# A change to a kernel

A Trainium2 kernel in raw Bass. Each change is traced through the code before it is run; then its result is given, and at the end why.

## The inputs

From the reference program:

~~~python
kernel_name = 'mk_xattn_seq_d4_seqx_r4_04d732'
~~~

The reference program's inputs, by name, type and shape:

~~~text
x: float32 [2, 512, 512]
ctx_2048: float32 [2, 1024, 512]
mask_Bx1xSxS2_ff0: float32 [2, 1, 512, 1024]
mask_BxS2_ik0: int32 [2, 1024]
L0_xattn_w_q: float32 [512, 512]
L0_xattn_w_k: float32 [512, 512]
L0_xattn_w_v: float32 [512, 512]
L0_xattn_w_o: float32 [512, 512]
L0_xattn_alpha: float32 []
L1_xattn_Wq: float32 [512, 512]
L1_xattn_bq: float32 [512]
L1_xattn_Wk: float32 [512, 128]
L1_xattn_bk: float32 [128]
L1_xattn_Wv: float32 [512, 128]
L1_xattn_bv: float32 [128]
L1_xattn_Wo: float32 [512, 512]
L1_xattn_bo: float32 [512]
L1_xattn_gamma: float32 [512]
L1_xattn_beta: float32 [512]
L2_xattn_ln1_scale: float32 [512]
L2_xattn_ln1_offset: float32 [512]
L2_xattn_wq1: float32 [512, 2048]
L2_xattn_bq1: float32 [2048]
L2_xattn_wk1: float32 [512, 2048]
L2_xattn_bk1: float32 [2048]
L2_xattn_wv1: float32 [512, 2048]
L2_xattn_bv1: float32 [2048]
L2_xattn_wo1: float32 [2048, 512]
L2_xattn_bo1: float32 [512]
L2_xattn_bias_k1: float32 [1, 1, 16, 128]
L2_xattn_bias_v1: float32 [1, 1, 16, 128]
L2_xattn_ln2_scale: float32 [512]
L2_xattn_ln2_offset: float32 [512]
L2_xattn_wq2: float32 [512, 2048]
L2_xattn_bq2: float32 [2048]
L2_xattn_wk2: float32 [512, 2048]
L2_xattn_bk2: float32 [2048]
L2_xattn_wv2: float32 [512, 2048]
L2_xattn_bv2: float32 [2048]
L2_xattn_wo2: float32 [2048, 512]
L2_xattn_bo2: float32 [512]
L2_xattn_bias_k2: float32 [1, 1, 16, 128]
L2_xattn_bias_v2: float32 [1, 1, 16, 128]
L2_xattn_ln_mlp_scale: float32 [512]
L2_xattn_ln_mlp_offset: float32 [512]
L2_xattn_w_fc1: float32 [512, 2048]
L2_xattn_b_fc1: float32 [2048]
L2_xattn_w_fc2: float32 [2048, 512]
L2_xattn_b_fc2: float32 [512]
L3_xattn_q_w: float32 [512, 512]
L3_xattn_q_b: float32 [512]
L3_xattn_kv_w: float32 [512, 1024]
L3_xattn_kv_b: float32 [1024]
L3_xattn_out_w: float32 [512, 512]
L3_xattn_out_b: float32 [512]
L3_xattn_postnorm_w: float32 [512]
L3_xattn_mlp_w1: float32 [512, 2048]
L3_xattn_mlp_b1: float32 [2048]
L3_xattn_mlp_w2: float32 [2048, 512]
L3_xattn_mlp_b2: float32 [512]
~~~

## The kernel

This version passes the check below. Parts that the changes do not touch are left out, as marked.

~~~python
from contextlib import ExitStack
import numpy as np
import concourse.bass as bass
from concourse import mybir
F32 = mybir.dt.float32
F32R = mybir.dt.float32r
I32 = mybir.dt.int32
ACT = mybir.ActivationFunctionType
ALU = mybir.AluOpType
AX = mybir.AxisListType
P = 128
B = 2
NQ = 512
NK = 1024
D = 512
KC = D // P
LT = NQ // P
ST = NK // P
F = 2048
# ... lines 20 to 25 left out
class Slots:
    def __init__(self, sem, name, slots, jobs, mixed=False):
        self.slots, self.jobs, self.mixed = slots, jobs, mixed
        self.full = sem(name + "_full")
        self.free = [sem(f"{name}_free{s}") for s in range(slots)] if mixed else [sem(name + "_free")]
        self.per = [len(range(s, jobs, slots)) for s in range(slots)]
    def credit(self, eng):
        for f in self.free:
            eng.sem_inc(f, 1 if self.mixed else self.slots)
        eng.sem_inc(self.full, self.jobs)
    def _wait(self, eng, g, counts):
        for s in sorted({s for s, _ in counts}):
            per_pass = self.per[s] if self.mixed else self.jobs
            eng.wait_ge(self.free[s], g * per_pass + max(v for c, v in counts if c == s))
    def _free(self, n):
        s = n % self.slots
        if self.mixed:
            return s, n // self.slots + 1
        before = n - self.slots
        if before < 0 and self.jobs % self.slots:
            before = (self.per[s] - 1) * self.slots + s - self.jobs
        return 0, before + 1 + self.slots
    def _done(self, n):
        return (n % self.slots, n // self.slots + 2) if self.mixed else (0, n + 1 + self.slots)
    def wait_free(self, eng, g, n, done=()):
        self._wait(eng, g, [self._free(n)] + [self._done(m) for m in done])
    def wait_done(self, eng, g, *done):
        self._wait(eng, g, [self._done(m) for m in done])
    def wait_full(self, eng, g, n):
        eng.wait_ge(self.full, g * self.jobs + (self.jobs + n + 1))
    def wait_full_before(self, eng, g, n):
        eng.wait_ge(self.full, g * self.jobs + (n + 1))
    def freed(self, n):
        return self.free[n % self.slots] if self.mixed else self.free[0]
def build(nc, t, out):
    ctx = ExitStack()
    sems = {}
    def sem(name):
        if name not in sems:
            sems[name] = ctx.enter_context(nc.semaphore(name))
        return sems[name]
    with ctx:
        uid = [0]
        def sb(stack, name, shape, dt=F32):
            uid[0] += 1
            return stack.enter_context(nc.sbuf_tensor(f"{name}_{uid[0]}", shape, dt))
        class Pair:
            def __init__(self, stack, name, shape):
                self.h = sb(stack, name + "_hi", shape, F32R)
                self.l = sb(stack, name + "_lo", shape, F32R)
            def __getitem__(self, key):
                return self.h[key], self.l[key]
        class View:
            def __init__(self, hi, lo):
                self.h, self.l = hi, lo
# ... lines 81 to 86 left out
        def as_f32(ap):
            return ap.bitcast(F32)
        ps = ctx.enter_context(nc.psum_tensor("ps", [P, 8, 512], F32))
        S_BANK, T_BANK, R_BANK = 0, 4, 6
        ident = sb(ctx, "ident", [P, P])
        X = sb(ctx, "X", [P, LT, D])
        XT = Pair(ctx, "XT", [P, KC, NQ])
# ... lines 94 to 97 left out
        zero_col = sb(ctx, "zero_col", [P, 1])
# ... lines 99 to 137 left out
        cols = sb(ctx, "cols", [P, n_vt * P])
# ... lines 139 to 149 left out
        def barrier(eng, s, b):
            apart(eng)
            eng.drain().then_inc(stage_done, 1)
# ... lines 153 to 157 left out
        stages = []
        def add(sp, pool, pe, act, dve):
# ... lines 160 to 172 stand in the diff
                return b * Turn.turns[self.halves] + self.nth
            def pe(self, pe, b):
                b = self.round_of(b)
# ... lines 176 to 205 stand in the diff
        s_ctx = [sem(f"ctx_loaded{h}") for h in range(2)]
        turn_x = Turn(X, XT)
        turn_c = Turn(ctx_nat, CT, halves=2)
        bar = new_barrier(3)
        def load_sp(sp, b):
            sp.dma_start(X[:, :, :], t["x"][b, :, :].rearrange("(r p) d -> p r d", p=P)).then_inc(s_x, 16)
# ... lines 212 to 270 left out
        def l0_sp(sp, b, s=bar):
# ... lines 272 to 345 left out
        def l0_act(act, b, s=bar):
            def split(n, dst, m):
# ... lines 348 to 417 left out
        def narrow(tag, acc, dh, rep, keys, scale, c_bq, c_bk, c_bv, w_q, w_k, w_v, w_o, bo, row_mask):
# ... lines 419 to 537 left out
            rz_done, att_hi, att_done = (sem(tag + x) for x in ("_rz_done", "_att_hi", "_att_done"))
# ... lines 539 to 549 left out
                a32_done, zb_done = sem(tag + "_a32_done"), sem(tag + "_zb_done")
# ... lines 551 to 797 left out
            def act_(act, b):
# ... lines 799 to 802 left out
                with act.Fori(0, C) as c:
                    g = b * C + c
                    for x in plan:
# ... lines 806 to 853 left out
                        elif x[0] == "oz":
# ... lines 855 to 861 left out
                            act.activation(att.h[:, grp, :], a32[:, :], ACT.Identity,
                                           bias=cols[:, bass.ds(c * groups + (c_bv + grp), 1)]).then_inc(att_hi, 1)
                barrier(act, done, b)
            def dve_(dve, b):
# ... lines 866 to 879 left out
                with dve.Fori(0, C) as c:
                    g = b * C + c
                    for x in plan:
# ... lines 883 to 914 left out
                        elif x[0] == "add" and x[1] % ZG:
                            t_ = x[1]
                            for j in range(4):
                                tile.wait_done(dve, g, 4 * t_ + j)
                                if t_ % ZG == 1:
                                    if j == 0:
                                        dve.wait_ge(z_done, g * (T // ZG) + (t_ // ZG + 1))
                                    first = pt[:, (t_ - 1) % 4, j, :]
                                else:
                                    dve.wait_ge(added, g * 3 * T + (16 + adds_before(t_) - 7 + j))
                                    first = zt[:, j, :]
# ... lines 926 to 962 left out
        def grouped():
# ... lines 964 to 975 left out
            first = ExitStack()
# ... lines 977 to 980 left out
            turned = sb(own, tag + "_turned", [P, 2, ST, NQ])
# ... lines 982 to 993 left out
            brow = sb(own, tag + "_bo", [P, D])
# ... lines 995 to 998 left out
            loaded = {k: sem(f"{tag}_loaded_{k}") for k in ("kv", "q", "o", "b", "m")}
            split = {k: sem(f"{tag}_split_{k}") for k in ("kv", "q", "o")}
# ... lines 1001 to 1004 left out
            e_done = sem(tag + "_exp_done")
# ... lines 1006 to 1014 stand in the diff
            ring_in = {q: [] for q in range(STEPS + TAIL)}
            ring_jobs = [("q", 0)]
            for c in range(C + 1):
# ... lines 1018 to 1022 left out
                for at_, x in todo:
                    ring_jobs.append(x)
                    ring_in[c * 32 + at_].append(x)
            ring_at, n_ring = {x: n for n, x in enumerate(ring_jobs)}, len(ring_jobs)
            def upto(eng, s, n):
                if n > 0:
# ... lines 1029 to 1035 stand in the diff
            def ring_wait(eng, b, x):
                eng.wait_ge(ring_full, b * n_ring + ring_at[x] + 1)
            def sp_(sp, b):
                sp.dma_start(raw_k[:, :, :], w_k.rearrange("(k p) n -> p k n", p=P)).then_inc(loaded["kv"], 16)
                sp.dma_start(raw_v[:, :, :], w_v.rearrange("(k p) n -> p k n", p=P)).then_inc(loaded["kv"], 16)
                for c in range(C):
                    g = b * C + c
                    upto(sp, split["q"], g)
                    sp.dma_start(raw_q[:, :, :], w_q.rearrange("(k p) (c n) -> c p k n", p=P, n=P)[c, :, :, :]
                                 ).then_inc(loaded["q"], 16)
                    if c == 0:
                        sp.dma_start(mask[:, :, :], t["mask_Bx1xSxS2_ff0"][b, 0, :, :].rearrange("(r p) s -> p r s", p=P)
                                     ).then_inc(loaded["m"], 16)
                        sp.dma_start(brow[:, :], t["L1_xattn_bo"].unsqueeze(0).broadcast_to([P, D])
                                     ).then_inc(loaded["b"], 16)
                    upto(sp, split["o"], g)
                    sp.dma_start(raw_o[:, :], w_o.rearrange("(c p) n -> c p n", p=P)[c, :, :]).then_inc(loaded["o"], 16)
# ... lines 1053 to 1139 left out
            def pe_(pe, b):
# ... lines 1141 to 1154 left out
                for q in range(STEPS + TAIL):
# ... lines 1156 to 1201 left out
                    if q % 32 in (16, 17, 18) and c + 1 < C:
                        if q % 32 == 16:
                            pe.wait_ge(split["q"], b * C + c + 2)
                            ring_turn(pe, b, ("q", c + 1))
                        pe_q(pe, b, c + 1, (q % 32 - 16,))
                    for x in ring_in[q]:
# ... lines 1208 to 1212 left out
                        if x[0] == "rzb":
                            pe.wait_ge(rzx_done, g + 1)
                            for lt in range(LT):
                                i = pe.transpose(ring[:, lt * P:(lt + 1) * P], rzx[:, lt, :], ident[:, :])
# ... lines 1217 to 1219 left out
                                i = pe.matmul(ring[32 * p_:32 * p_ + 32, :], fold[:, :], parts[:, p_, :],
                                              start=True, stop=True, skip_group_check=True)
# ... lines 1222 to 1228 stand in the diff
                barrier(pe, done, b)
            def act_q(act, b, c):
                ring_wait(act, b, ("q", c))
                act.activation(qd.h[:, :], ring, ACT.Identity, bias=bq_s[:, c:c + 1]).then_inc(kq_hi, 1)
            def act_(act, b):
                for h in range(2):
                    act.wait_ge(pre_full, b * 6 + h + 1)
                    act.activation(kd.h[:, h * 512:(h + 1) * 512], ps[:, h, :], ACT.Identity,
                                   bias=cols[:, c_bk:c_bk + 1]).then_inc(kq_hi, 1)
                act_q(act, b, 0)
                for h in range(2):
                    act.wait_ge(pre_full, b * 6 + h + 3)
                    act.activation(vt[:, h * 512:(h + 1) * 512], ps[:, 2 + h, :], ACT.Copy).then_inc(v_done, 1)
# ... lines 1242 to 1247 left out
                for q in range(STEPS + TAIL):
                    c = q // 32
                    k = q - LAG_E
                    if 0 <= k < STEPS:
# ... lines 1252 to 1254 left out
                        act.activation(units[:, k % U, :], units[:, k % U, :], ACT.Exp, bias=nmx[:, k % U:k % U + 1],
                                       scale=-1.0, accum_out=z[:, k // 32 % 2, lt, u:u + 1]).then_inc(e_done, 1)
                    k = q - LAG_T
                    if 0 <= k < STEPS:
# ... lines 1259 to 1262 left out
                        act.activation(turned[:, hd % 2, 0:4, k % 4 * P:(k % 4 + 1) * P],
                                       ps[:, T_BANK, :].rearrange("p (v n) -> p v n", v=4),
                                       ACT.Copy).then_inc(t_free[0], 1)
                    if q >= LAG_PV + 6 and (q - LAG_PV - 6) % 8 == 0 and (q - LAG_PV - 6) // 8 < C * 4:
# ... lines 1267 to 1270 left out
                        act.activation(parts[:, pair % 4, :], ps[:, O_BANK, :], ACT.Copy).then_inc(o_free, 1)
                    for x in ring_in[q]:
                        if x[0] == "q":
                            act_q(act, b, x[1])
                        elif x[0] == "rzb":
# ... lines 1276 to 1282 stand in the diff
            def dve_q(dve, b, c):
                dve.wait_ge(kq_hi, b * KQ + c + 3)
                dve.scalar_tensor_tensor(out=qd.l[:, :], in0=ring, scalar=bq_s[:, c:c + 1], in1=as_f32(qd.h[:, :]),
                                         op0=ALU.add, op1=ALU.subtract).then_inc(kq_done, 1)
            def dve_(dve, b):
                for h in range(2):
                    dve.wait_ge(kq_hi, b * KQ + h + 1)
                    dve.scalar_tensor_tensor(out=kd.l[:, h * 512:(h + 1) * 512], in0=ps[:, h, :],
                                             scalar=cols[:, c_bk:c_bk + 1], in1=as_f32(kd.h[:, h * 512:(h + 1) * 512]),
                                             op0=ALU.add, op1=ALU.subtract).then_inc(kq_done, 1)
                dve_q(dve, b, 0)
                dve.wait_ge(loaded["m"], b * 16 + 16)
                for lt in range(LT):
                    dve.tensor_scalar(mask[:, lt, :], mask[:, lt, :], -1.0e38, None, ALU.max)
                dve.wait_ge(loaded["b"], b * 16 + 16)
                for lt in range(LT):
                    dve.tensor_tensor(X[:, lt, :], X[:, lt, :], brow[:, :], ALU.add)
                dve.drain()
                for q in range(STEPS + TAIL):
# ... lines 1302 to 1312 left out
                    if 0 <= k < STEPS:
                        n = b * STEPS + k
                        hd = k // 4
                        upto(dve, pv_done, 2 * (b * C * HEADS + hd - 2) + 2)
                        dve.wait_ge(t_full[1], n + 1)
                        dve.tensor_copy(turned[:, hd % 2, 4:8, k % 4 * P:(k % 4 + 1) * P],
                                        ps[:, T_BANK + 1, :].rearrange("p (v n) -> p v n", v=4)).then_inc(t_free[1], 1)
                    if c and q % 32 == 2:
                        dve.wait_ge(e_done, b * STEPS + c * 32)
                        upto(dve, rzx_done, b * C + c - 1)
                        dve.reciprocal(rz[:, :, :], z[:, (c - 1) % 2, :, :]).then_inc(rz_done, 1)
                    for x in ring_in[q]:
# ... lines 1325 to 1331 stand in the diff
                            dve.wait_ge(att_hi, g + 1)
                            dve.scalar_tensor_tensor(out=att.l[:, :], in0=a32[:, :],
                                                     scalar=cols[:, c_bv + x[1]:c_bv + x[1] + 1],
                                                     in1=as_f32(att.h[:, :]), op0=ALU.add,
                                                     op1=ALU.subtract).then_inc(att_done, 1)
                        elif x[0] == "o":
                            ring_wait(dve, b, x)
                            dve.tensor_tensor(X[:, x[2], :], ring, X[:, x[2], :], ALU.add).then_inc(o_added, 1)
                barrier(dve, done, b)
            add(sp_, pool_, pe_, act_, dve_)
            own.close()
        def wide(i_):
            tag, nth = "w", int(i_) - 1
            own = ExitStack()
            H, C = 16, 8
            SC = float(1.0 / np.sqrt(np.float32(P)))
            W = {"k": t["L2_xattn_wk" + i_], "q": t["L2_xattn_wq" + i_], "v": t["L2_xattn_wv" + i_],
# ... lines 1349 to 1404 left out
            t_full, t_hi, t_free = (sem(tag + n) for n in ("_turn_full", "_turn_hi", "_turn_free"))
            s_full, s_free = sem(tag + "_score_full"), sem(tag + "_score_free")
# ... lines 1407 to 1414 stand in the diff
            done = new_barrier()
# ... lines 1416 to 1421 stand in the diff
                if key[0] in "xo":
                    eng.wait_ge(xo_done, r * n_xo + xo_of[c, key] + 1)
# ... lines 1424 to 1433 left out
            def view(name):
                if name == "o":
                    return W["o"].rearrange("(c k p) n -> c p k n", p=P, k=2)
                return W[name].rearrange("(k p) (c n) -> c p k n", p=P, n=256)
            def raw_of(i, name):
                return raw[:, i % 2, :].rearrange("p (k n) -> p k n", k=2 if name == "o" else KC)
            def sp_(sp, b):
                r = b * 2 + nth
                sp.wait_ge(row_clear, r + 1)
                sp.dma_start(row[0:1, :], t["L2_xattn_bo" + i_].unsqueeze(0)).then_inc(row_loaded, 16)
# ... lines 1444 to 1451 stand in the diff
                                                     t["L2_xattn_bias_v" + i_].rearrange("a b (c h) k -> (a b c) (h k)", h=2))):
                                sp.dma_start(vrow[:, n, :], src[c, :].unsqueeze(0).broadcast_to([P, 256])
                                             ).then_inc(rows_loaded, 16)
                barrier(sp, done, b)
            def pool_(pool, b):
                r = b * 2 + nth
                pool.memset(row[:, :], 0.0).then_inc(row_clear, 1)
                pool.wait_ge(row_loaded, r * 16 + 16)
# ... lines 1460 to 1466 stand in the diff
                            else:
                                wait_full(pool, r, c - 1, {"k": ("k", 1, 1), "q": ("q", 1), "v": ("v", 3)}[name])
                        hi, lo = w[name][:, :, :]
# ... lines 1470 to 1476 stand in the diff
                        pool.tensor_tensor(raw_of(i, name), raw_of(i, name),
                                           cols[:, c_xv + 2 * c:c_xv + 2 * c + 2].unsqueeze(2).broadcast_to([P, 2, D]),
                                           ALU.mult)
# ... lines 1480 to 1486 stand in the diff
                barrier(pool, done, b)
            def pe_(pe, b):
                r = b * 2 + nth
                pe.wait_ge(xk_done, r + 1)
                for c, *x in steps:
# ... lines 1492 to 1494 left out
                        wait_bank(pe, r, c, x)
# ... lines 1496 to 1509 stand in the diff
                        i.then_inc(full[work[c, x][0]], 1)
                    elif x[0] == "x":
# ... lines 1512 to 1518 left out
                                          start=False, stop=True, skip_group_check=True)
# ... lines 1520 to 1526 stand in the diff
                                        CT[:, k, (2 * x[1] + q) * P:(2 * x[1] + q + 1) * P], w["v"][:, k, :],
                                        k == 0 and q == 0, k == KC - 1)
                        i.then_inc(full[work[c, x][0]], 1)
                    elif x[0] == "s":
# ... lines 1531 to 1535 left out
                        upto(pe, s_free, r * n_s + sn - 1)
# ... lines 1537 to 1561 left out
                    elif x[0] == "o":
                        _, u, lt = x
# ... lines 1564 to 1570 stand in the diff
                pe.matmul(ps[:, T_BANK, :], ones[:, :], row_p.h[:, :], start=True, stop=False)
                pe.matmul(ps[:, T_BANK, :], ones[:, :], row_p.l[:, :], start=False, stop=True)
# ... lines 1573 to 1577 left out
            def act_(act, b):
                r = b * 2 + nth
                for c, *x in steps:
                    x = tuple(x)
                    g = r * C + c
                    if x[0] == "k":
# ... lines 1584 to 1586 left out
                        act.activation(kt.h[:, u, h * 512:(h + 1) * 512], bank(c, x), ACT.Identity,
                                       bias=cols[:, n:n + 1]).then_inc(hi_done, 1)
                    elif x[0] == "q":
                        wait_full(act, r, c, x)
                        n = c_bq + 2 * c + x[1]
                        act.activation(qt.h[:, x[1], :], bank(c, x), ACT.Identity,
                                       bias=cols[:, n:n + 1]).then_inc(hi_done, 1)
# ... lines 1594 to 1598 left out
                    elif x[0] == "e":
# ... lines 1600 to 1602 left out
                        act.activation(ex[:, u, lt:lt + 1], xl[:, u, lt:lt + 1], ACT.Exp,
                                       bias=nm[:, u, lt:lt + 1], scale=SC)
                        act.activation(prob[:, u, lt, :].rearrange("p (h w) -> p h w", h=2),
                                       ps[:, S_BANK + 2 * (sn % 2):S_BANK + 2 * (sn % 2) + 2, :], ACT.Exp,
                                       bias=nm[:, u, lt:lt + 1], scale=SC,
# ... lines 1608 to 1616 left out
            def dve_(dve, b):
                r = b * 2 + nth
                src = cols[:, c_xk:c_xk + H]
# ... lines 1620 to 1702 left out
                dve.wait_ge(own_d, n_own + 4 * C)
                for lt in range(LT):
                    dve.wait_ge(last_full, r * LT + lt + 1)
                    if lt == 0:
                        dve.drain()
                    dve.scalar_tensor_tensor(out=X[:, lt, :], in0=ps[:, S_BANK + lt, :], scalar=rz[:, 1, lt:lt + 1],
                                             in1=X[:, lt, :], op0=ALU.mult, op1=ALU.add)
                dve.drain()
                for lt in range(LT):
                    dve.tensor_tensor(X[:, lt, :], ps[:, T_BANK, :], X[:, lt, :], ALU.add)
                barrier(dve, done, b)
            add(sp_, pool_, pe_, act_, dve_)
            own.close()
        norms = [0, 0]
        def norm(tag, src, eps, c_scale, c_shift, rms=False, first=None):
# ... lines 1718 to 1735 stand in the diff
                        sp.dma_start(gb[:, i, :], first[i].unsqueeze(0).broadcast_to([P, D])).then_inc(rows_ld, 16)
# ... lines 1737 to 1788 stand in the diff
        def mlp(nth, func, w1, w2, c_b1, b2, last):
            tag = "mlp"
            own = ExitStack()
            N, W, G = F // P, 3, 2
            raw1, raw2 = sb(own, tag + "_raw1", [P, W, KC, P]), sb(own, tag + "_raw2", [P, W, D])
            p1 = Pair(own, tag + "_w1", [P, W, KC, P])
            brow = sb(own, tag + "_b2", [P, D])
            p2 = Pair(own, tag + "_w2", [P, W, D])
            g32 = sb(own, tag + "_g32", [P, G, NQ])
            gp = Pair(own, tag + "_g", [P, G, NQ])
# ... lines 1799 to 1808 stand in the diff
                if n > 0:
                    eng.wait_ge(s, n)
            def loads(r, i):
                return r * len(range(i % W, N, W)) + i // W + 1
            def sp_(sp, b):
                r = b * 2 + nth
                for i in range(N):
                    upto(sp, w1_split, r * N + i - W + 1 if i >= W else 0)
# ... lines 1817 to 1821 left out
                    if i == 1:
                        sp.dma_start(brow[:, :], b2.unsqueeze(0).broadcast_to([P, D])).then_inc(b_ld, 16)
                if last:
                    sp.wait_ge(sum_done, r + 1)
                    sp.dma_start(out[b, :, :].rearrange("(r p) d -> p r d", p=P), res[:, :, :]).then_inc(stored, 16)
# ... lines 1827 to 1839 left out
            def pe_(pe, b):
                r = b * 2 + nth
                def first(i):
# ... lines 1843 to 1849 left out
                for i in range(N):
                    pe.wait_ge(w2_split, r * N + i + 1)
                    pe.wait_ge(g_lo, r * N + i + 1)
# ... lines 1853 to 1861 left out
            def act_(act, b):
                r = b * 2 + nth
                act.activation(warm[:, :], zero_col[:, :], func)
                for i in range(N):
                    act.wait_ge(hid_full, r * N + i + 1)
                    upto(act, g_lo, r * N + i - G + 1 if i >= G else 0)
                    act.activation(g32[:, i % G, :], ps[:, H_BANK + i % 4, :], func,
                                   bias=cols[:, c_b1 + i:c_b1 + i + 1]).then_inc(g_done, 1)
# ... lines 1870 to 1881 stand in the diff
                second(1)
# ... lines 1883 to 1890 stand in the diff
                        second(i + 2)
# ... lines 1892 to 1899 stand in the diff
                dve.drain().then_inc(sum_done, 1)
                barrier(dve, done, b)
            add(sp_, pool_, pe_, act_, dve_)
            own.close()
        turn_1 = Turn(X, XT)
        bar = new_barrier(3)
        def turn_stage(turner, s):
# ... lines 1907 to 1916 left out
            def dve_(dve, b):
                turner.dve(dve, b)
                barrier(dve, s, b)
# ... lines 1920 to 2010 left out
~~~

## The check

Each version is built for the chip and then run in the instruction-level simulator with its race detector on. The run must end, and the outputs must be finite and agree with the reference within bounds. A version can fail by a data race, a semaphore race, a deadlock, NaN or inf, wrong values, a read of memory that it has not written, or a refusal by the build. The simulator fills memory that was never written with NaN and refuses most reads of bytes that still belong to an earlier tile.

## Change 1, to the kernel above

~~~diff
--- before.py
+++ after.py
@@ -160,13 +160,13 @@
             stages.append({"sp": sp, "pool": pool, "pe": pe, "act": act, "dve": dve})
         class Turn:
             turns = {1: 0, 2: 0}
-            def __init__(self, src, dst, halves=1, scale=None, shift=None, tmp=None):
+            def __init__(self, src, dst, halves=1):
                 name = f"turn{halves}"
                 self.halves, self.nth = halves, Turn.turns[halves]
                 Turn.turns[halves] += 1
-                self.src, self.dst, self.scale, self.shift, self.tmp = src, dst, scale, shift, tmp
+                self.src, self.dst = src, dst
                 self.jobs = [(c, h) for h in range(halves) for c in range(KC)]
-                self.ring = Slots(sem, name, 2, len(self.jobs))
+                self.ring = Slots(sem, name, 4, len(self.jobs))
                 self.hi = sem(name + "_hi_done")
                 credits.append(self.ring)
             def round_of(self, b):
@@ -176,30 +176,22 @@
                 for n, (c, h) in enumerate(self.jobs):
                     self.ring.wait_free(pe, b, n)
                     for r in range(4):
-                        i = pe.transpose(ps[:, T_BANK + n % 2, r * P:(r + 1) * P],
+                        i = pe.transpose(ps[:, T_BANK + n % 4, r * P:(r + 1) * P],
                                          self.src[:, 4 * h + r, c * P:(c + 1) * P], ident[:, :])
                     i.then_inc(self.ring.full, 1)
             def act(self, act, b):
                 b = self.round_of(b)
                 for n, (c, h) in enumerate(self.jobs):
                     self.ring.wait_full(act, b, n)
-                    bank = ps[:, T_BANK + n % 2, :]
-                    hi = self.dst.h[:, c, h * 512:(h + 1) * 512]
-                    if self.scale is None:
-                        act.activation(hi, bank, ACT.Copy).then_inc(self.hi, 1)
-                        continue
-                    sc = cols[:, self.scale + c:self.scale + c + 1]
-                    sh = zero_col[:, :] if self.shift is None else cols[:, self.shift + c:self.shift + c + 1]
-                    act.activation(self.tmp[:, n % 2, :], bank, ACT.Identity, bias=sh, scale=sc)
-                    act.activation(hi, bank, ACT.Identity, bias=sh, scale=sc).then_inc(self.hi, 1)
+                    act.activation(self.dst.h[:, c, h * 512:(h + 1) * 512], ps[:, T_BANK + n % 4, :],
+                                   ACT.Copy).then_inc(self.hi, 1)
             def dve(self, dve, b):
                 b = self.round_of(b)
                 for n, (c, h) in enumerate(self.jobs):
                     dve.wait_ge(self.hi, b * len(self.jobs) + n + 1)
-                    src = ps[:, T_BANK + n % 2, :] if self.scale is None else self.tmp[:, n % 2, :]
                     hi = self.dst.h[:, c, h * 512:(h + 1) * 512]
                     lo = self.dst.l[:, c, h * 512:(h + 1) * 512]
-                    dve.tensor_tensor(lo, src, as_f32(hi), ALU.subtract).then_inc(self.ring.freed(n), 1)
+                    dve.tensor_tensor(lo, ps[:, T_BANK + n % 4, :], as_f32(hi), ALU.subtract).then_inc(self.ring.freed(n), 1)
         l0 = ExitStack()
         ctx_nat = sb(l0, "ctx_nat", [P, ST, D])
         s_x = sem("x_loaded")
@@ -1006,9 +998,9 @@
             t_full = [sem(f"{tag}_turn_full{i}") for i in range(2)]
             t_free = [sem(f"{tag}_turn_free{i}") for i in range(2)]
             pv_done, o_free = sem(tag + "_pv_done"), sem(tag + "_o_free")
-            ring_full, o_added = sem(tag + "_ring_full"), sem(tag + "_o_added")
-            rz_done, rzx_done, rzb_done = (sem(tag + x) for x in ("_rz_done", "_rzx_done", "_rzb_done"))
-            a32_done, att_hi, att_done = (sem(tag + x) for x in ("_a32_done", "_att_hi", "_att_done"))
+            ring_full, o_added = sem(tag + "_ring_full"), sem("o_added")
+            rz_done, rzx_done = sem(tag + "_rz_done"), sem(tag + "_rzx_done")
+            rzb_done, a32_done, att_hi, att_done = (sem(x) for x in ("rzb_done", "a32_done", "att_hi", "att_done"))
             done = new_barrier()
             O_BANK, W_BANK = 6, 7
             ring = ps[:, W_BANK, :]
@@ -1029,7 +1021,7 @@
                     eng.wait_ge(s, n)
             def ring_turn(pe, b, x):
                 if ring_at[x]:
-                    y, n = ring_jobs[ring_at[x] - 1], b * C
+                    y, n = ring_jobs[ring_at[x] - 1], b * 2 * C
                     s_, n = {"q": (kq_done, b * KQ + 2), "rzb": (rzb_done, n), "fold": (a32_done, n),
                              "o": (o_added, n * LT)}[y[0]]
                     pe.wait_ge(s_, n + 1 + (y[1] * LT + y[2] if y[0] == "o" else y[1]))
@@ -1222,7 +1214,7 @@
                         else:
                             lt = x[2]
                             if lt == 0:
-                                pe.wait_ge(att_done, g + 1)
+                                pe.wait_ge(att_done, b * 2 * C + x[1] + 1)
                                 pe.wait_ge(split["o"], g + 1)
                             i = mm3(pe, ring, att[:, lt * P:(lt + 1) * P], wo[:, :], True, True)
                         i.then_inc(ring_full, 1)
@@ -1276,7 +1268,7 @@
                             ring_wait(act, b, x)
                             act.activation(rzb[:, :], ring, ACT.Copy).then_inc(rzb_done, 1)
                         elif x[0] == "fold":
-                            act.wait_ge(a32_done, b * C + x[1] + 1)
+                            act.wait_ge(a32_done, b * 2 * C + x[1] + 1)
                             act.activation(att.h[:, :], a32[:, :], ACT.Identity,
                                            bias=cols[:, c_bv + x[1]:c_bv + x[1] + 1]).then_inc(att_hi, 1)
                 barrier(act, done, b)
@@ -1325,7 +1317,7 @@
                         if x[0] == "q":
                             dve_q(dve, b, x[1])
                         elif x[0] == "fold":
-                            g = b * C + x[1]
+                            g = b * 2 * C + x[1]
                             ring_wait(dve, b, x)
                             dve.wait_ge(rzb_done, g + 1)
                             dve.tensor_tensor(a32[:, :], ring, rzb[:, :], ALU.mult).then_inc(a32_done, 1)
@@ -1407,8 +1399,8 @@
             max_own, max_done = sem(tag + "_max_own"), sem(tag + "_max_done")
             v_sum, v_hi, v_done = (sem(tag + n) for n in ("_v_sum", "_v_hi", "_v_done"))
             own_d = sem(tag + "_dve_own")
-            loaded = {k: sem(f"{tag}_loaded_{k}") for k in "kqvo"}
-            split = {k: sem(f"{tag}_split_{k}") for k in "kqvo"}
+            loaded = [sem(f"{tag}_raw_loaded{i}") for i in range(2)]
+            split = sem(tag + "_split")
             rows_loaded, row_loaded = sem(tag + "_rows_loaded"), sem(tag + "_row_loaded")
             cv_done, row_clear, xk_done = (sem(tag + x) for x in ("_cv_done", "_row_clear", "_xk_done"))
             row_done, last_full = sem(tag + "_row_done"), sem(tag + "_last_full")
@@ -1416,6 +1408,8 @@
             def upto(eng, s, n):
                 if n > 0:
                     eng.wait_ge(s, n)
+            def split_no(g, name):
+                return g * 4 + "kqvo".index(name) + 1
             def bank(c, key):
                 return ps[:, R_BANK + work[c, key][0], :]
             def wait_freed(eng, r, c, key):
@@ -1444,8 +1438,8 @@
                 for c in range(C):
                     g = r * C + c
                     for i, name in enumerate("kqvo"):
-                        upto(sp, split["vokq"[i]], g if i < 2 else g + 1)
-                        sp.dma_start(raw_of(i, name), view(name)[c, :, :, :]).then_inc(loaded[name], 16)
+                        upto(sp, split, g * 4 + i - 1)
+                        sp.dma_start(raw_of(i, name), view(name)[c, :, :, :]).then_inc(loaded[i % 2], 16)
                         if i == 1:
                             upto(sp, cv_done, g)
                             for n, src in enumerate((t["L2_xattn_bv" + i_].rearrange("(c n) -> c n", n=256),
@@ -1460,7 +1454,7 @@
                 for c in range(C):
                     g = r * C + c
                     for i, name in enumerate("kqvo"):
-                        pool.wait_ge(loaded[name], g * 16 + 16)
+                        pool.wait_ge(loaded[i % 2], (g * 2 + i // 2 + 1) * 16)
                         if c:
                             if name == "o":
                                 wait_full(pool, r, c, ("o", 1, 3))
@@ -1470,7 +1464,7 @@
                         pool.tensor_copy(hi, raw_of(i, name))
                         pool.drain()
                         if name != "o":
-                            pool.tensor_tensor(lo, raw_of(i, name), as_f32(hi), ALU.subtract).then_inc(split[name], 1)
+                            pool.tensor_tensor(lo, raw_of(i, name), as_f32(hi), ALU.subtract).then_inc(split, 1)
                             continue
                         pool.tensor_tensor(lo, raw_of(i, name), as_f32(hi), ALU.subtract)
                         pool.drain()
@@ -1480,7 +1474,7 @@
                         for h in range(2):
                             pool.drain()
                             pool.tensor_tensor(row[:, :], row[:, :], raw_of(i, name)[:, h, :], ALU.add)
-                        pool.drain().then_inc(split[name], 1)
+                        pool.drain().then_inc(split, 1)
                 pool.tensor_copy(row_p.h[:, :], row[:, :])
                 pool.drain()
                 pool.tensor_tensor(row_p.l[:, :], row[:, :], as_f32(row_p.h[:, :]), ALU.subtract).then_inc(row_done, 1)
@@ -1496,14 +1490,14 @@
                     if x[0] == "k":
                         _, u, h = x
                         if u == 0 and h == 0:
-                            pe.wait_ge(split["k"], g + 1)
+                            pe.wait_ge(split, split_no(g, "k"))
                         for k in range(KC):
                             i = mm3(pe, bank(c, x), w["k"][:, k, u * P:(u + 1) * P], CT[:, k, h * 512:(h + 1) * 512],
                                     k == 0, k == KC - 1)
                         i.then_inc(full[work[c, x][0]], 1)
                     elif x[0] == "q":
                         if x[1] == 0:
-                            pe.wait_ge(split["q"], g + 1)
+                            pe.wait_ge(split, split_no(g, "q"))
                         for k in range(KC):
                             i = mm3(pe, bank(c, x), w["q"][:, k, x[1] * P:(x[1] + 1) * P], XT[:, k, :],
                                     k == 0, k == KC - 1)
@@ -1520,7 +1514,7 @@
                         i.then_inc(full[work[c, x][0]], 1)
                     elif x[0] == "v":
                         if x[1] == 0:
-                            pe.wait_ge(split["v"], g + 1)
+                            pe.wait_ge(split, split_no(g, "v"))
                         for q in range(2):
                             for k in range(KC):
                                 i = mm3(pe, bank(c, x)[:, q * 256:(q + 1) * 256],
@@ -1564,7 +1558,7 @@
                         if lt == 0:
                             d = c if u == 0 else c - 1
                             pe.wait_ge(lo_done, r * n_hi + hi_of[d, ("a", u)] + 1)
-                            pe.wait_ge(split["o"], r * C + d + 1)
+                            pe.wait_ge(split, split_no(r * C + d, "o"))
                         mm3(pe, bank(c, x), att[:, lt * P:(lt + 1) * P], w["o"][:, u, :], True,
                             True).then_inc(full[work[c, x][0]], 1)
                 pe.wait_ge(row_done, r + 1)
@@ -1718,18 +1712,24 @@
             own = ExitStack()
             sb(own, tag + "_next_stage", [P, AHEAD // 4])
             xn = sb(own, tag + "_xn", [P, LT, D])
-            tmp = sb(own, tag + "_tmp", [P, 2, NQ])
+            tmp = sb(own, tag + "_tmp", [P, KC, NQ])
             stats, mv = sb(own, tag + "_st", [P, LT, 6]), sb(own, tag + "_mv", [P, LT, 2])
             ve, sd, rs = (sb(own, tag + n, [P, LT]) for n in ("_ve", "_sd", "_rs"))
             gb = sb(own, tag + "_gb", [P, 2, D]) if first else None
-            turn_n = Turn(xn, XT, scale=c_scale, shift=c_shift, tmp=tmp)
             rows_ld = sem(tag + "_rows_loaded") if first else None
             var_done, sqrt_done, xn_done = (sem(n) for n in ("var_done", "sqrt_done", "xn_done"))
+            turned, by_act = sem("norm_turned"), sem("norm_by_act")
             rounds = 2 if first else 1
             nth, round0 = norms[0], norms[1]
             norms[0] += 1
             norms[1] += rounds
             done = new_barrier(3)
+            BY_ACT = 2
+            def run(b):
+                return b * norms[0] + nth
+            def affine(c):
+                return (cols[:, c_scale + c:c_scale + c + 1],
+                        zero_col[:, :] if c_shift is None else cols[:, c_shift + c:c_shift + c + 1])
             def sp_(sp, b):
                 if first:
                     for i in range(2):
@@ -1737,52 +1737,73 @@
             def pool_(pool, b):
                 pass
             def pe_(pe, b):
-                pe.wait_ge(xn_done, b * norms[0] + (nth + 1))
-                turn_n.pe(pe, b)
+                for lt in range(LT):
+                    pe.wait_ge(xn_done, run(b) * LT + lt + 1)
+                    for c in range(KC):
+                        i = pe.transpose(ps[:, T_BANK + c, lt * P:(lt + 1) * P], xn[:, lt, c * P:(c + 1) * P], ident[:, :])
+                        if lt == LT - 1:
+                            i.then_inc(turned, 1)
                 barrier(pe, done, b)
             def act_(act, b):
                 for r in range(rounds):
                     act.wait_ge(var_done, b * norms[1] + (round0 + r + 1))
                     act.activation(sd[:, :], ve[:, :], ACT.Sqrt).then_inc(sqrt_done, 1)
-                turn_n.act(act, b)
+                for c in range(KC):
+                    sc, sh = affine(c)
+                    act.wait_ge(turned, run(b) * KC + c + 1)
+                    act.activation(XT.h[:, c, :], ps[:, T_BANK + c, :], ACT.Identity, bias=sh, scale=sc).then_inc(by_act, 1)
+                    if c < BY_ACT:
+                        act.activation(tmp[:, c, :], ps[:, T_BANK + c, :], ACT.Identity, bias=sh,
+                                       scale=sc).then_inc(by_act, 1)
                 barrier(act, done, b)
-            def dve_(dve, b):
-                for r in range(rounds):
-                    e = first[2] if first and r == 0 else eps
-                    if rms:
-                        for lt in range(LT):
-                            dve.tensor_tensor_reduce(xn[:, lt, :], src[:, lt, :], src[:, lt, :], 1.0, 0.0, ALU.mult,
-                                                     ALU.add, ve[:, lt:lt + 1])
-                        dve.drain()
-                        dve.tensor_scalar(ve[:, :], ve[:, :], 1.0 / D, float(e), ALU.mult, ALU.add).then_inc(var_done, 1)
-                    else:
-                        for lt in range(LT):
-                            dve.bn_stats(stats[:, lt, :], src[:, lt, :])
-                        dve.drain()
-                        for lt in range(LT):
-                            dve.bn_aggr(mv[:, lt, :], stats[:, lt, :])
-                        dve.drain()
-                        dve.tensor_scalar(ve[:, :], mv[:, :, 1], float(e), None, ALU.add).then_inc(var_done, 1)
-                    dve.wait_ge(sqrt_done, b * norms[1] + (round0 + r + 1))
-                    dve.reciprocal(rs[:, :], sd[:, :])
+            def moments(dve, b, r, e):
+                if rms:
+                    for lt in range(LT):
+                        dve.tensor_tensor_reduce(xn[:, lt, :], src[:, lt, :], src[:, lt, :], 1.0, 0.0, ALU.mult,
+                                                 ALU.add, ve[:, lt:lt + 1])
+                    dve.drain()
+                    dve.tensor_scalar(ve[:, :], ve[:, :], 1.0 / D, float(e), ALU.mult, ALU.add).then_inc(var_done, 1)
+                else:
+                    for lt in range(LT):
+                        dve.bn_stats(stats[:, lt, :], src[:, lt, :])
                     dve.drain()
                     for lt in range(LT):
-                        if rms:
-                            dve.tensor_scalar(xn[:, lt, :], src[:, lt, :], rs[:, lt:lt + 1], None, ALU.mult)
-                        else:
-                            dve.tensor_scalar(xn[:, lt, :], src[:, lt, :], mv[:, lt, 0:1], rs[:, lt:lt + 1],
+                        dve.bn_aggr(mv[:, lt, :], stats[:, lt, :])
+                    dve.drain()
+                    dve.tensor_scalar(ve[:, :], mv[:, :, 1], float(e), None, ALU.add).then_inc(var_done, 1)
+            def deviation(dve, b, r):
+                dve.wait_ge(sqrt_done, b * norms[1] + (round0 + r + 1))
+                dve.reciprocal(rs[:, :], sd[:, :])
+                dve.drain()
+            def dve_(dve, b):
+                if first:
+                    moments(dve, b, 0, first[2])
+                    dve.wait_ge(rows_ld, b * 32 + 32)
+                    for lt in range(LT):
+                        dve.scalar_tensor_tensor(out=xn[:, lt, :], in0=src[:, lt, :], scalar=mv[:, lt, 0:1],
+                                                 in1=gb[:, 0, :], op0=ALU.subtract, op1=ALU.mult)
+                    deviation(dve, b, 0)
+                    for lt in range(LT):
+                        dve.scalar_tensor_tensor(out=src[:, lt, :], in0=xn[:, lt, :], scalar=rs[:, lt:lt + 1],
+                                                 in1=gb[:, 1, :], op0=ALU.mult, op1=ALU.add)
+                    dve.drain()
+                moments(dve, b, rounds - 1, eps)
+                deviation(dve, b, rounds - 1)
+                for lt in range(LT):
+                    if rms:
+                        i = dve.tensor_scalar(xn[:, lt, :], src[:, lt, :], rs[:, lt:lt + 1], None, ALU.mult)
+                    else:
+                        i = dve.tensor_scalar(xn[:, lt, :], src[:, lt, :], mv[:, lt, 0:1], rs[:, lt:lt + 1],
                                               ALU.subtract, ALU.mult)
-                    if r < rounds - 1:
-                        dve.drain()
-                        dve.wait_ge(rows_ld, b * 32 + 32)
-                        for lt in range(LT):
-                            dve.tensor_tensor(xn[:, lt, :], xn[:, lt, :], gb[:, 0, :], ALU.mult)
-                        dve.drain()
-                        for lt in range(LT):
-                            dve.tensor_tensor(src[:, lt, :], xn[:, lt, :], gb[:, 1, :], ALU.add)
-                        dve.drain()
-                dve.drain().then_inc(xn_done, 1)
-                turn_n.dve(dve, b)
+                    i.then_inc(xn_done, 1)
+                for c in range(BY_ACT, KC):
+                    sc, sh = affine(c)
+                    dve.wait_ge(turned, run(b) * KC + c + 1)
+                    dve.tensor_scalar(tmp[:, c, :], ps[:, T_BANK + c, :], sc, sh, ALU.mult, ALU.add)
+                dve.drain()
+                for c in range(KC):
+                    dve.wait_ge(by_act, run(b) * (KC + BY_ACT) + c + 1 + min(c + 1, BY_ACT))
+                    dve.tensor_tensor(XT.l[:, c, :], tmp[:, c, :], as_f32(XT.h[:, c, :]), ALU.subtract)
                 barrier(dve, done, b)
             add(sp_, pool_, pe_, act_, dve_)
             own.close()
@@ -1799,10 +1820,10 @@
             warm = sb(own, tag + "_warm", [P, 1])
             res = sb(own, tag + "_res", [P, LT, D]) if last else X
             ld1, ld2 = ([sem(f"{tag}_w{w}_loaded{i}") for i in range(W)] for w in "12")
-            w1_split, w2_hi, w2_split = (sem(tag + x) for x in ("_w1_split", "_w2_hi", "_w2_split"))
-            hid_full, g_done, g_hi, g_lo = (sem(tag + x) for x in ("_hid_full", "_g_done", "_g_hi", "_g_lo"))
+            w1_split, w2_split, own_d = (sem(tag + x) for x in ("_w1_split", "_w2_split", "_dve_own"))
+            hid_full, g_done, g_lo = (sem(tag + x) for x in ("_hid_full", "_g_done", "_g_lo"))
             prod_done, row_done, sum_done = (sem(tag + x) for x in ("_product_done", "_last_row_done", "_sum_done"))
-            b_ld, x_done, stored = (sem(tag + x) for x in ("_b2_loaded", "_x_done", "_stored"))
+            b_ld, stored = sem(tag + "_b2_loaded"), sem(tag + "_stored")
             done = new_barrier()
             H_BANK = 4
             def upto(eng, s, n):
@@ -1870,12 +1891,16 @@
                 barrier(act, done, b)
             def dve_(dve, b):
                 r = b * 2 + nth
+                hi_parts = [r * 2 * N]
+                def hi_part(i):
+                    hi_parts[0] += 1
+                    i.then_inc(own_d, 1)
+                    dve.wait_ge(own_d, hi_parts[0])
                 def second(i):
                     w = i % W
                     dve.wait_ge(ld2[w], loads(r, i) * 16)
                     upto(dve, prod_done, r * (N - 1) + i - W + 1 if i >= W else 0)
-                    dve.tensor_copy(p2.h[:, w, :], raw2[:, w, :]).then_inc(w2_hi, 1)
-                    dve.wait_ge(w2_hi, r * N + i + 1)
+                    hi_part(dve.tensor_copy(p2.h[:, w, :], raw2[:, w, :]))
                     dve.tensor_tensor(p2.l[:, w, :], raw2[:, w, :], as_f32(p2.h[:, w, :]),
                                       ALU.subtract).then_inc(w2_split, 1)
                 second(0)
@@ -1883,8 +1908,7 @@
                 for i in range(N):
                     dve.wait_ge(g_done, r * N + i + 1)
                     upto(dve, prod_done, r * (N - 1) + i - G + 1 if i >= G else 0)
-                    dve.tensor_copy(gp.h[:, i % G, :], g32[:, i % G, :]).then_inc(g_hi, 1)
-                    dve.wait_ge(g_hi, r * N + i + 1)
+                    hi_part(dve.tensor_copy(gp.h[:, i % G, :], g32[:, i % G, :]))
                     dve.tensor_tensor(gp.l[:, i % G, :], g32[:, i % G, :], as_f32(gp.h[:, i % G, :]),
                                       ALU.subtract).then_inc(g_lo, 1)
                     if i + 2 < N:
@@ -1892,8 +1916,8 @@
                     if 4 <= i < 8:
                         if i == 4:
                             dve.wait_ge(b_ld, r * 16 + 16)
-                        dve.tensor_tensor(X[:, i - 4, :], X[:, i - 4, :], brow[:, :], ALU.add).then_inc(x_done, 1)
-                dve.wait_ge(x_done, (r + 1) * LT)
+                        dve.tensor_tensor(X[:, i - 4, :], X[:, i - 4, :], brow[:, :], ALU.add)
+                dve.drain()
                 for lt in range(LT):
                     dve.wait_ge(row_done, r * LT + lt + 1)
                     dve.tensor_tensor(res[:, lt, :], ps[:, lt, :], X[:, lt, :], ALU.add)
~~~

### Trace

1. The diff, hunk by hunk.
   - `Turn`: `scale`, `shift`, `tmp` go; the ring grows from 2 to 4 slots, so PSUM banks become `T_BANK + n % 4`, 4 to 7.
   - `grouped` semaphores: `o_added`, `rzb_done`, `a32_done`, `att_hi`, `att_done` lose their tag.
   - `ring_turn`, the PE `o` branch, the ACT `fold` branch, the DVE `fold` branch: the base per round goes from `b * C` to `b * 2 * C`.
   - `wide`: four `loaded` semaphores become two, one per slot of `raw`; four `split` become one, read through `split_no`.
   - `norm`: its own transposes into banks 4 to 7, `norm_turned`, `norm_by_act`, `tmp` of `KC` rows, affine work divided between ACT and DVE, the first normalisation fused.
   - `mlp`: `w2_hi`, `g_hi` become `own_d`; `x_done` becomes a drain.

2. `Turn`. For `turn1`, `jobs` = 4 and `slots` = 4. `_free(0)` gives `before` = -4, no correction since 4 % 4 = 0, and the value 1; job 3 gives 4. The credit is 4, so round 0 starts at once. Round 1 asks 4 + 1 = 5 for job 0, met by the first `freed` increment of round 0. For `turn2` with 8 jobs, job 4 asks 5: job 0 freed. For `turn1`, `wait_full` asks 4 + n + 1 in round 0 over a credit of 4. DVE reads a bank only after `self.hi`, so ACT has finished it. The counts close. Whether two Turns in flight now meet in banks 6 and 7 with another stage depends on omitted stage lines.

3. `wide` raw slots. Load m = 4g + i goes to slot i % 2 after `split` >= m - 1, which is the split of load m - 2, the slot's previous tenant. For m = 2 the wait is 1; for m = 31 it is 30. Pool waits `loaded[i % 2]` >= (2g + i//2 + 1) * 16: for g = 0, i = 2 that is 32 on semaphore 0. Could two DMAs share one semaphore in flight, which the Trainium skill's DMA page warns lets a count be filled early? Load m + 2 is issued only after load m was split, so only one is in flight per semaphore. Pool increments `split` once per name, in the order k, q, v, o; `split_no` gives 4g + 1 to 4g + 4. This agrees.

4. `norm`, DVE chain. In the `first` branch, `moments` drains before `mv` is read, `deviation` drains before `rs` and `xn` are read, and a drain follows the write of `src`. `sd` is rewritten by ACT only after the second `var_done`, later than the drained reciprocal. `xn_done` is `run(b) * 4 + lt + 1`, incremented by each producing instruction. `turned` gets 4 per run; bank 4 + c is complete at c + 1, because only the last `lt` increments.

5. `norm`, subtract. ACT increments `by_act` for c = 0 twice (1, 2), c = 1 twice (3, 4), c = 2 (5), c = 3 (6). The waits are c + 1 + min(c + 1, 2): 2, 4, 5, 6, with 6 per run. `tmp` rows 2 and 3 are DVE's own, drained. `tmp` has grown by 4 KiB per partition, and the stage total cannot be formed from the printed lines.

6. `norm`, bank reads. For c = 2 and 3, ACT reads bank 4 + c into `XT.h` and DVE reads the same bank into `tmp`, both after `turned`, with nothing between them. Is this a PSUM conflict? The Trainium skill's PSUM page says ScalarE and VectorE reads of one bank and quadrant at once raise a collision. ACT first makes four activations of 512 elements on banks 4 and 5, while DVE needs two reads to finish banks 6 and 7, so overlap in time is unlikely. The hazard is unordered but both sides are reads of the same data. It stays a possible fault.

7. `mlp`. `hi_part` counts 16 calls from `second` and 16 from the g loop per run, so 32 = 2N, matching `hi_parts = [r * 2 * N]`. Each wait asks for exactly the increment just attached. The `X` additions are covered by `dve.drain()` before `res` is formed. This closes.

8. `grouped`, who increments the renamed semaphores. `rzb_done` is incremented by `act.activation(rzb[:, :], ring, ACT.Copy).then_inc(rzb_done, 1)`, once per `rzb` job, so once per c: C per round. `a32_done`, `att_hi` and `att_done` likewise get C per round, and `o_added` gets C * LT. The waits now take 2C per round. Does something else supply the other C?

9. Test. `grouped()` takes no argument, fixes `L1_xattn` tensors, and waits `loaded["m"]` at `b * 16 + 16` for one mask load per round, so it runs once per b. `narrow` names its semaphores `tag + "_att_hi"`, `tag + "_att_done"`, `tag + "_a32_done"`; the leading underscore keeps them distinct from `att_hi`, `att_done`, `a32_done` for any tag. The printed `wide` lines use `hi_done` and `lo_done`. The hunks add no other user of the bare names. A hidden earlier user would have had counts of its own fitted without these increments, so it could not be fitted to the sharing unchanged. On the printed lines, only `grouped` increments them.

10. Round b = 0: the base is 0, `rzb` 0 gives `rzb_done` = 1, and the `fold` 0 waits ask 1. All waits agree with the old code, ending at `rzb_done` = C, `o_added` = C * LT.

11. Round b = 1: `ring_full` and `rzx_done` still use `b * n_ring` and `b * C`, so PE reaches `rzb` 0 and ACT copies it, making `rzb_done` = C + 1. DVE's code at `fold` 0 has `dve.wait_ge(rzb_done, g + 1)` with g = 2C, asking 2C + 1. For any C >= 1 this is above C + 1. Whichever ring job follows `rzb` 0, `ring_turn` also makes PE wait for `rzb_done` >= 2C + 1.

12. Can a later increment rescue it? The next `rzb_done` increment needs ACT past `ring_wait` for `rzb` 1, which PE must fill, and PE is stopped in `ring_turn` right after `rzb` 0. The count stays at C + 1 and `barrier` is never reached. `B = 2`, so round 1 does run.

13. Weighing. Certain on every schedule is the hang in `grouped` at b = 1. The unordered bank reads of step 6 come earlier but are read against read and spaced in time, so they rank second. The omitted neighbours of banks 6 and 7 remain unknown. The forecast is a deadlock: PE waits for `rzb_done` 2C + 1 while the count stops at C + 1.

Verdict before the run: it deadlocks (chance of passing: 8 in 100).

### Result

The version failed with a data race.

~~~text
PsumBankConflict: PSUM bank conflict (core 0): Activation READ(ps) and the earlier DVE READ(ps) both use PSUM bank 6, partitions 0-31, and nothing orders them: the earlier instruction is DVE instruction #527 and engine Activation is only synchronized with DVE instructions through #526.
Prior Instruction I-33324 : DVE TensorScalarPtr wait:S[norm_turned]>=3 out=[dt.float32@n1_tmp_70_set+1024:[[2048, 128], [1, 512]]] in=[dt.float32@ps_set+3072:[[4096, 128], [1, 512]], dt.float32@cols_12_set+11:[[256, 128], [1, 1]], dt.float32@cols_12_set+15:[[256, 128], [1, 1]]] op0=AluOpType.mult reverse0=False op1=AluOpType.add reverse1=False apply_transpose=False is_tensor_scalar_addr=False is_scalar_tensor_tensor=False is_tensor_tensor_scan=False negate_second_output=False 
Current Instruction I-27658 : ACT Activation wait:S[norm_turned]>=3 out=[dt.float32r@XT_hi_3_set+1024:[[2048, 128], [1, 512]]] in=[dt.float32@ps_set+3072:[[4096, 128], [1, 512]], dt.float32@cols_12_set+15:[[256, 128], [1, 1]], dt.float32@cols_12_set+11:[[256, 128], [1, 1]], 0] func=ActivationFunctionType.Identity  update:S[norm_by_act]++1
~~~

## Trying a fix

Step 6 found this: I-33324 (DVE) and I-27658 (Activation) both read bank 6 after `norm_turned` >= 3; read against read still conflicts. DVE should wait for `by_act`, counting ACT's read. Steps 8 to 11 found a likely hidden hang: `b * 2 * C` needs `b * C`.

~~~diff
--- before.py
+++ after.py
@@ -1022,5 +1022,5 @@
             def ring_turn(pe, b, x):
                 if ring_at[x]:
-                    y, n = ring_jobs[ring_at[x] - 1], b * 2 * C
+                    y, n = ring_jobs[ring_at[x] - 1], b * C
                     s_, n = {"q": (kq_done, b * KQ + 2), "rzb": (rzb_done, n), "fold": (a32_done, n),
                              "o": (o_added, n * LT)}[y[0]]
@@ -1215,5 +1215,5 @@
                             lt = x[2]
                             if lt == 0:
-                                pe.wait_ge(att_done, b * 2 * C + x[1] + 1)
+                                pe.wait_ge(att_done, g + 1)
                                 pe.wait_ge(split["o"], g + 1)
                             i = mm3(pe, ring, att[:, lt * P:(lt + 1) * P], wo[:, :], True, True)
@@ -1269,5 +1269,5 @@
                             act.activation(rzb[:, :], ring, ACT.Copy).then_inc(rzb_done, 1)
                         elif x[0] == "fold":
-                            act.wait_ge(a32_done, b * 2 * C + x[1] + 1)
+                            act.wait_ge(a32_done, b * C + x[1] + 1)
                             act.activation(att.h[:, :], a32[:, :], ACT.Identity,
                                            bias=cols[:, c_bv + x[1]:c_bv + x[1] + 1]).then_inc(att_hi, 1)
@@ -1318,5 +1318,5 @@
                             dve_q(dve, b, x[1])
                         elif x[0] == "fold":
-                            g = b * 2 * C + x[1]
+                            g = b * C + x[1]
                             ring_wait(dve, b, x)
                             dve.wait_ge(rzb_done, g + 1)
@@ -1799,5 +1799,5 @@
                 for c in range(BY_ACT, KC):
                     sc, sh = affine(c)
-                    dve.wait_ge(turned, run(b) * KC + c + 1)
+                    dve.wait_ge(by_act, run(b) * (KC + BY_ACT) + BY_ACT + c + 1)
                     dve.tensor_scalar(tmp[:, c, :], ps[:, T_BANK + c, :], sc, sh, ALU.mult, ALU.add)
                 dve.drain()
~~~

For `c` = 2 and 3 DVE now waits for `by_act` 5 and 6 per run, the increments attached to ACT's reads of banks 6 and 7. ACT waits for nothing from that DVE loop, so no cycle arises, and ACT's own wait on `turned` carries PE's order over. The `grouped` bases match C increments per round. The risk is a left-out user of the bare semaphore names, which would upset those counts. Chance of passing: 77 in 100.

The patched version passed the check.

The run confirms the order cures the bank conflict; the patched version was not run on a chip. DVE now reads banks 6 and 7 after ACT, which gives up DVE's reading while ACT works on banks 4 and 5; making ACT wait for DVE instead would keep that overlap. The four `grouped` edits take back the change's doubled base but keep the bare names. No run tested them alone, so the hang is not proven.

## Why change 1 failed

The deciding rule is the Trainium skill's on the PSUM page: two engines on one bank and quadrant at the same time collide, reads against reads included. Before the change, the normalisation's `Turn` had ACT alone read the bank, with DVE subtracting from `tmp`; in an unscaled `Turn`, DVE read only after `self.hi`.

On a chip a real overlap gives error 1004 and mostly wrong reads. Whether the two reads overlap is not run.

The trace in hindsight. Step 6 reached the exact pair and then discounted it as reads of the same data, although the page it cited counts reads against reads. It also leaned on "overlap in time is unlikely", but the check asks for an order, and the failing version prints no wait that gives one. Step 13 repeated "read against read and spaced in time" and put the hang first, while conceding that the bank reads come earlier. Its forecast of a deadlock missed, and its "Certain on every schedule" was too strong, since the run stopped at the bank reads of round 0 and the counts rest partly on left-out lines. The lines `act.wait_ge(turned, ...)` and `dve.wait_ge(turned, ...)` were enough to show the fault.

Steps 8 to 12 named a second fault in `grouped`. Their arithmetic follows from the printed lines, but the hang was not run, because the simulator stopped at the bank conflict. The patched version passed with the base at `b * C` and the names still bare, which agrees with C increments per round; it does not show what the doubled base would have done.

To carry over. When a change lets two engines use one PSUM bank, list each bank's reads and writes by engine and require an order, direct or through a chain of waits, between any two engines on one bank and quadrant, even if both only read and seem apart in time.
